# A change to a kernel

A Trainium2 kernel in Tile for eight cores. Each change is traced through the code before it is run; then its result is given, and at the end why.

## The inputs

From the reference program:

~~~python
kernel_name = 'mk_seq_postln_d1_jaxref_r8_a51fd0'
~~~

The reference program's inputs, by name, type and shape, before any split over the cores:

~~~text
L0_attn_x: bfloat16 [4, 1024, 128]
L0_attn_w_aq: bfloat16 [128, 8, 128]
L0_attn_w_ak: bfloat16 [128, 8, 128]
L0_attn_w_av: bfloat16 [128, 8, 128]
L0_attn_w_ao: bfloat16 [8, 128, 128]
L0_ffn_w1_w: bfloat16 [512, 128]
L0_ffn_w1_s: bfloat16 [512]
L0_ffn_w2_w: bfloat16 [512, 128]
L0_ffn_w2_s: bfloat16 [512]
L0_ffn_h1_w: bfloat16 [512, 512]
L0_ffn_h1_s: bfloat16 [512]
L0_ffn_h2_w: bfloat16 [512, 512]
L0_ffn_h2_s: bfloat16 [512]
L0_ffn_w3_w: bfloat16 [128, 512]
L0_ffn_w3_s: bfloat16 [128]
~~~

## The kernel

This version passes the check below.

~~~python
import numpy as np
import ml_dtypes
from contextlib import ExitStack
import concourse.bass as bass
from concourse import mybir
from concourse.libnrt import (
    PhysicalAddress,
    get_dma_mask_from_physical,
    logical_to_physical_core_id,
)
F32 = mybir.dt.float32
BF16 = mybir.dt.bfloat16
ACT = mybir.ActivationFunctionType
ALU = mybir.AluOpType
ENG = mybir.EngineType
NH = 4
T = 1024
EPS = 1e-5
ALL = ("core_a", "core_b", "hbm")
CHUNKS = {"W": (0, 4), "U": (4, 2), "V": (6, 2)}
def input_shard_spec():
    spec = {
        "L0_attn_x": (("core_a", "core_b"), None, None),
        "L0_attn_w_aq": (None, "hbm", None),
        "L0_attn_w_ak": (None, "hbm", None),
        "L0_attn_w_av": (None, "hbm", None),
        "L0_attn_w_ao": ("hbm", None, None),
    }
    for n in ("w1", "w2", "h1", "h2", "w3"):
        spec[f"L0_ffn_{n}_w"] = (ALL, None)
        spec[f"L0_ffn_{n}_s"] = (ALL,)
    return spec
def _tables():
    pos = np.arange(T, dtype=np.float64)
    freq = np.power(10000.0, -np.arange(64, dtype=np.float64) / 64)
    ang = freq[:, None] * pos[None, :]
    cos = np.cos(ang)
    sin = np.sin(ang)
    tab = np.zeros((128, 2, 2, 512), np.float64)
    for half in range(2):
        for row in (0, 64):
            tab[row : row + 64, half, 0] = cos[:, half * 512 : half * 512 + 512]
            tab[row : row + 64, half, 1] = sin[:, half * 512 : half * 512 + 512]
    pair = np.zeros((128, 2, 128))
    for r in range(8):
        for a in range(16):
            pair[r * 16 + a, 0, (r // 2) * 16 + a] = 1
            pair[r * 16 + a, 1, 64 + (r // 2) * 16 + a] = 1
    small = np.concatenate([np.eye(128), pair.reshape(128, 256)], axis=1)
    bf = ml_dtypes.bfloat16
    return np.ascontiguousarray(tab.reshape(128, 2048)).astype(bf), small.astype(bf)
def _score_tiles(q0, nq):
    tiles = []
    cur, width = [], 0
    off = [(J, max(0, J + 1 - q0)) for J in range(q0 + nq - 1)]
    for J, i0 in sorted(off, key=lambda p: p[1]):
        w = (nq - i0) * 128
        for t in tiles:
            if t[1] + w <= 512:
                t[0].append((J, i0, nq - i0, t[1]))
                t[1] += w
                break
        else:
            tiles.append([[(J, i0, nq - i0, 0)], w])
    diag = [(q0 + i, i, 1, i * 128) for i in range(nq)]
    if nq * 128 + tiles[-1][1] <= 512:
        short = tiles.pop()
        tiles.append([diag + [(J, i0, n, c + nq * 128) for J, i0, n, c in short[0]], nq * 128 + short[1]])
    else:
        tiles.append([diag, nq * 128])
    return tiles[-1:] + tiles[:-1]
def kernel(tc, ins, outs):
    nc = tc.nc
    out = outs[0]
    x = ins["L0_attn_x"]
    tab_np, small_np = _tables()
    tab_d = nc.inline_tensor(tab_np, name="rope_tab")
    small_d = nc.inline_tensor(small_np, name="small_tab")
    V, G = nc.vector, nc.gpsimd
    es = ExitStack()
    with es:
        const = es.enter_context(tc.tile_pool(name="const", bufs=1))
        work = es.enter_context(tc.tile_pool(name="work", bufs=2))
        dram = es.enter_context(tc.tile_pool(name="dram", bufs=1, space=bass.MemoryType.DRAM))
        ps_s = es.enter_context(tc.tile_pool(name="ps_s", bufs=2, space=bass.MemoryType.PSUM))
        ps_r = es.enter_context(tc.tile_pool(name="ps_r", bufs=4, space=bass.MemoryType.PSUM))
        rx, snd, fin, gat = {}, {}, {}, {}
        for c, (q0, nq) in CHUNKS.items():
            rx[c] = const.tile([128, nq, 128], BF16, name=f"rx{c}")
            snd[c] = const.tile([128, nq, 128], BF16, name=f"snd{c}")
        for g in range(2):
            fin[g] = const.tile([128, 2, 128], BF16, name=f"fin{g}")
            gat[g] = dram.tile([4, 512, 128], BF16, name=f"gat{g}")
        wmine = const.tile([128, 704], BF16, name="wmine")
        wall = const.tile([128, 8, 704], BF16, name="wall")
        cc = es.enter_context(
            tc.collective(
                replica_groups=[list(range(8))],
                shared_outs=[*(t[:] for t in rx.values()), *(t[:] for t in gat.values()), wall[:]],
                sems=6,
            )
        )
        sem_rx = dict(zip("WUV", cc.sems[0:3]))
        sem_gat = cc.sems[3:5]
        sem_w = cc.sems[5]
        small = const.tile([128, 384], BF16, name="small")
        tab = const.tile([128, 2, 2, 512], BF16, name="tab")
        xn = const.tile([128, 8, 128], BF16, name="xn")
        wq = const.tile([128, 512], BF16, name="wq")
        wk = const.tile([128, 512], BF16, name="wk")
        wv = const.tile([128, 512], BF16, name="wv")
        wo = const.tile([128, 4, 128], BF16, name="wo")
        w12 = const.tile([128, 128], BF16, name="w12")
        h12 = const.tile([128, 512], BF16, name="h12")
        w3n = const.tile([16, 512], BF16, name="w3n")
        s12 = const.tile([128, 1], BF16, name="s12")
        sh12 = const.tile([128, 1], BF16, name="sh12")
        s3 = const.tile([16, 1], BF16, name="s3")
        ident = small[:, 0:128]
        xr = x[0].rearrange("(k p) m -> p k m", p=128)
        col = lambda n: ins[f"L0_ffn_{n}_s"][:].rearrange("(p o) -> p o", o=1)
        nc.sync.dma_start(out=xn[:, 0:4], in_=xr[:, 0:4])
        nc.scalar.dma_start(out=wk[:], in_=ins["L0_attn_w_ak"][:].rearrange("m h d -> m (h d)"))
        nc.sync.dma_start(out=small[:, 0:128], in_=small_d[:, 0:128])
        nc.scalar.dma_start(out=wq[:], in_=ins["L0_attn_w_aq"][:].rearrange("m h d -> m (h d)"))
        nc.sync.dma_start(out=tab[:, 0], in_=tab_d[:, 0:1024])
        nc.sync.dma_start(out=wv[:], in_=ins["L0_attn_w_av"][:].rearrange("m h d -> m (h d)"))
        nc.sync.dma_start(out=wo[:], in_=ins["L0_attn_w_ao"][:].rearrange("h d m -> d h m"))
        nc.sync.dma_start(out=xn[:, 4:8], in_=xr[:, 4:8])
        nc.sync.dma_start(out=tab[:, 1], in_=tab_d[:, 1024:2048])
        nc.sync.dma_start(out=h12[0:64], in_=ins["L0_ffn_h1_w"][:])
        nc.sync.dma_start(out=h12[64:128], in_=ins["L0_ffn_h2_w"][:])
        nc.sync.dma_start(out=w12[0:64], in_=ins["L0_ffn_w1_w"][:])
        nc.sync.dma_start(out=w12[64:128], in_=ins["L0_ffn_w2_w"][:])
        nc.sync.dma_start(out=w3n[:], in_=ins["L0_ffn_w3_w"][:])
        nc.sync.dma_start(out=small[:, 128:384], in_=small_d[:, 128:384])
        warm = const.tile([128, 512], BF16, name="warm")
        V.memset(warm[:], 0.0)
        warm_f = const.tile([128, 1], F32, name="warm_f")
        nc.scalar.activation(out=warm_f[:], in_=warm[:, 0:1], func=ACT.Exp)
        mhalf = const.tile([128, 2, 1], F32, name="mhalf")
        G.memset(mhalf[:], -0.5)
        vp = const.tile([128, 8, 4, 130], BF16, name="vp")
        G.memset(vp[:, :, :, 128:130], 1.0)
        with nc.allow_non_contiguous_dma(reason="small scale vectors"):
            G.dma_start(out=s12[0:64], in_=col("w1"))
            G.dma_start(out=s12[64:128], in_=col("w2"))
            G.dma_start(out=sh12[0:64], in_=col("h1"))
            G.dma_start(out=sh12[64:128], in_=col("h2"))
            G.dma_start(out=s3[:], in_=col("w3"))
        def warmup(n):
            pt = ps_s.tile([128, 1024], F32, name="pwarm", tag="s")
            for _ in range(n):
                nc.tensor.matmul(pt[:, 0:512], lhsT=warm[:, 0:128], rhs=warm[:], start=True, stop=True)
        xT = const.tile([128, 1024], BF16, name="xT")
        rot = {
            kind: [const.tile([128, 2, 1024], BF16, name=f"{kind}r{p}") for p in range(2)] for kind in "qk"
        }
        weo = {kind: const.tile([128, 2, 2, 2, 64], BF16, name=f"weo{kind}") for kind in "kq"}
        for kind, raw in (("k", wk), ("q", wq)):
            w5 = raw[:].rearrange("m (p hh eo d) -> m p eo hh d", p=2, hh=2, eo=2)
            for p in range(2):
                V.tensor_copy(weo[kind][:, p], w5[:, p])
        wvT = const.tile([128, 512], BF16, name="wvT")
        wvo = const.tile([128, 512], BF16, name="wvo")
        def evac(eng, out, in_):
            if eng is V:
                V.tensor_copy(out, in_)
            else:
                nc.scalar.copy(out=out, in_=in_)
        def xpose(hf, eng):
            pt = ps_r.tile([128, 512], BF16, name="pt", tag="r")
            for k in range(4):
                nc.tensor.transpose(pt[:, k * 128 : k * 128 + 128], xn[:, hf * 4 + k, :], ident)
            evac(eng, xT[:, hf * 512 : hf * 512 + 512], pt[:])
        def rope(kind, p, hf, eng=None, eng2=None):
            rhs = xT[:, hf * 512 : hf * 512 + 512]
            ab = work.tile([128, 2, 512], BF16, name="ab", bufs=3)
            t = work.tile([128, 2, 2, 512], BF16, name="ropet", bufs=3)
            def part(eo):
                def go():
                    pr = ps_r.tile([128, 512], F32, name="pr", tag="r")
                    nc.tensor.matmul(
                        pr[:], lhsT=weo[kind][:, p, eo].rearrange("m a d -> m (a d)"), rhs=rhs, start=True, stop=True
                    )
                    evac(eng if eo == 0 else eng2, ab[:, eo, :], pr[:])
                    V.tensor_tensor(
                        out=t[:, eo],
                        in0=ab[:, eo, :].rearrange("p (o n) -> p o n", o=1).to_broadcast([128, 2, 512]),
                        in1=tab[:, hf],
                        op=ALU.mult,
                    )
                    if eo == 1:
                        dst = rot[kind][p]
                        c = slice(hf * 512, hf * 512 + 512)
                        V.tensor_tensor(out=dst[:, 0, c], in0=t[:, 0, 0], in1=t[:, 1, 1], op=ALU.subtract)
                        G.tensor_tensor(out=dst[:, 1, c], in0=t[:, 1, 0], in1=t[:, 0, 1], op=ALU.add)
                return go
            return [part(0), part(1)]
        def vprep():
            pt = ps_r.tile([128, 512], BF16, name="pt", tag="r")
            for h in range(4):
                nc.tensor.transpose(pt[:, h * 128 : h * 128 + 128], wv[:, h * 128 : h * 128 + 128], ident)
            nc.scalar.copy(out=wvT[:], in_=pt[:])
        def vprep2():
            pw = ps_r.tile([128, 512], F32, name="pw", tag="r")
            for h in range(4):
                nc.tensor.matmul(
                    pw[:, h * 128 : h * 128 + 128], lhsT=wvT[:, h * 128 : h * 128 + 128], rhs=wo[:, h, :], start=True, stop=True
                )
            nc.scalar.copy(out=wvo[:], in_=pw[:])
        def vproj(k, eng=None):
            def go():
                pv_ = ps_r.tile([128, 512], F32, name="pvp", tag="r")
                nc.tensor.matmul(pv_[:], lhsT=xT[:, k * 128 : k * 128 + 128], rhs=wvo[:], start=True, stop=True)
                evac(eng, vp[:, k, :, 0:128], pv_[:].rearrange("p (h d) -> p h d", h=4))
            return go
        w12s = const.tile([128, 128], BF16, name="w12s")
        h12s = const.tile([128, 512], BF16, name="h12s")
        w3s = const.tile([16, 512], BF16, name="w3s")
        def wscale():
            V.tensor_scalar(out=w12s[:], in0=w12[:], scalar1=s12[:], scalar2=None, op0=ALU.mult)
            for dst, src, sc in ((h12s, h12, sh12), (w3s, w3n, s3)):
                V.tensor_scalar(
                    out=dst[:].rearrange("p (k R j) -> p k R j", k=4, R=8),
                    in0=src[:].rearrange("p (R k j) -> p k R j", k=4, R=8),
                    scalar1=sc[:],
                    scalar2=None,
                    op0=ALU.mult,
                )
        def wpose():
            pt = ps_r.tile([128, 704], BF16, name="ptw", tag="r")
            nc.tensor.transpose(pt[:, 0:128], w12s[:], ident)
            for k in range(4):
                nc.tensor.transpose(pt[:, 128 + k * 128 : 256 + k * 128], h12s[:, k * 128 : k * 128 + 128], ident)
            for k in range(4):
                nc.tensor.transpose(pt[:, 640 + k * 16 : 656 + k * 16], w3s[:, k * 128 : k * 128 + 128], small[0:16, 0:16])
            V.tensor_copy(wmine[:].rearrange("p (j n) -> p n j", j=16), pt[:].rearrange("p (n j) -> p n j", j=16))
            inc = cc.remote_dma_broadcast_einops(wall[:], wmine[:], remote_sem=sem_w, repeat="R p n -> S p R n")
            cc.wait_inc(sem_w, inc, acquire=[wall[:]])
        wallv = wall[:].rearrange("p R (j n) -> p n (R j)", j=16)
        def w_l1(which, c):
            return wallv[:, which * 4 + c, :]
        def w_h(which, k, c):
            return wallv[:, 8 + k * 8 + which * 4 + c, :]
        def w_o(k):
            return wallv[:, 40 + k, :]
        acc = {c: const.tile([128, nq, 128], F32, name=f"acc{c}") for c, (q0, nq) in CHUNKS.items()}
        def attn(c, p):
            q0, nq = CHUNKS[c]
            tiles = _score_tiles(q0, nq)
            P = work.tile([128, 4, 2, 512], BF16, name="P", bufs=2)
            qr, kr = rot["q"][p], rot["k"][p]
            where = {}
            spieces = []
            for n, (items, width) in enumerate(tiles):
                for J, i0, ni, o in items:
                    for i in range(ni):
                        where[J, i0 + i] = (n, o + i * 128)
                def score(n=n, items=items, width=width):
                    ps = ps_s.tile([128, 2, 512], F32, name="ps", tag="s")
                    for J, i0, ni, o in items:
                        for eo in range(2):
                            for hh in range(2):
                                rows = slice(hh * 64, hh * 64 + 64)
                                qc = (q0 + i0) * 128
                                nc.tensor.matmul(
                                    ps[:, hh, o : o + ni * 128],
                                    lhsT=kr[rows, eo, J * 128 : J * 128 + 128],
                                    rhs=qr[rows, eo, qc : qc + ni * 128],
                                    start=(eo == 0),
                                    stop=(eo == 1),
                                )
                    nc.scalar.activation(
                        out=P[:, n, :, 0:width], in_=ps[:, :, 0:width], func=ACT.Exp, scale=1.0 / 128
                    )
                    if n == 0:
                        dg = P[:, n, :, 0 : nq * 128].rearrange("p h (b i) -> p h b i", i=128)
                        G.affine_select(
                            out=dg,
                            in_=dg,
                            pattern=[[0, 2], [0, nq], [1, 128]],
                            compare_op=ALU.is_ge,
                            fill=0.0,
                            base=0,
                            channel_multiplier=-1,
                        )
                spieces.append(score)
            def pvpart(hh, i0):
                def go():
                    pv = ps_r.tile([128, 2, 256], F32, name="pv", tag="r")
                    h = 2 * p + hh
                    for s in range(2):
                        last = q0 + i0 + s
                        for J in range(last + 1):
                            n, o = where[J, i0 + s]
                            nc.tensor.matmul(
                                pv[:, s, 0:129],
                                lhsT=P[:, n, hh, o : o + 128],
                                rhs=vp[:, J, h, 0:129],
                                start=(J == 0),
                                stop=(J == last),
                            )
                    rinv = work.tile([128, 2, 1], F32, name="rinv")
                    V.reciprocal(rinv[:], pv[:, :, 128:129])
                    tmp = work.tile([128, 2, 128], F32, name="tmp", bufs=3)
                    V.tensor_tensor(
                        out=tmp[:], in0=pv[:, :, 0:128], in1=rinv[:].to_broadcast([128, 2, 128]), op=ALU.mult
                    )
                    ac = acc[c][:, i0 : i0 + 2, :]
                    if h == 0:
                        V.scalar_tensor_tensor(
                            out=ac, in0=xn[:, q0 + i0 : q0 + i0 + 2, :], scalar=0.5, in1=tmp[:], op0=ALU.mult, op1=ALU.add
                        )
                    elif h == 3:
                        V.tensor_tensor(out=snd[c][:, i0 : i0 + 2, :], in0=ac, in1=tmp[:], op=ALU.add)
                    else:
                        G.tensor_tensor(out=ac, in0=ac, in1=tmp[:], op=ALU.add)
                return go
            return spieces, [pvpart(hh, i0) for hh in range(2) for i0 in range(0, nq, 2)]
        def a2a(c):
            inc = cc.remote_dma_broadcast_einops(
                rx[c][:], snd[c][:], remote_sem=sem_rx[c], rearrange="R (S a) k m -> S (R a) k m"
            )
            cc.wait_inc(sem_rx[c], inc, acquire=[rx[c][:]])
        def layernorm(src, dst, nt):
            st = work.tile([128, 2, 6], F32, name="st")
            mv = work.tile([128, 2, 2], F32, name="mv")
            for t in range(nt):
                V.bn_stats(out=st[:, t, :], in_=src[:, t, :])
                V.bn_aggr(out=mv[:, t, :], in_=st[:, t, :])
            ve = work.tile([128, 2, 1], F32, name="ve")
            V.tensor_scalar(out=ve[:, 0:nt], in0=mv[:, 0:nt, 1:2], scalar1=EPS, scalar2=None, op0=ALU.add)
            rstd = work.tile([128, 2, 1], F32, name="rstd")
            G.tensor_tensor(out=rstd[:, 0:nt], in0=ve[:, 0:nt], in1=mhalf[:, 0:nt], op=ALU.pow)
            for t in range(nt):
                V.tensor_scalar(
                    out=dst[:, t, :], in0=src[:, t, :], scalar1=mv[:, t, 0:1], scalar2=rstd[:, t, :], op0=ALU.subtract, op1=ALU.mult
                )
        def ffn(c):
            q0, nq = CHUNKS[c]
            nt = nq // 2
            N = nt * 128
            S = {}
            def f_in():
                p1 = ps_r.tile([128, nt, 128], F32, name="p1", tag="r")
                rv = rx[c][:].rearrange("p (t o) m -> p t o m", o=2)
                for o in range(2):
                    nc.tensor.matmul(
                        p1[:], lhsT=small[:, 128 + o * 128 : 256 + o * 128], rhs=rv[:, :, o, :], start=(o == 0), stop=(o == 1)
                    )
                S["y"] = work.tile([128, nt, 128], BF16, name=f"y{c}")
                layernorm(p1, S["y"], nt)
            def f_t():
                pt = ps_r.tile([128, N], BF16, name="pt", tag="r")
                for t in range(nt):
                    nc.tensor.transpose(pt[:, t * 128 : t * 128 + 128], S["y"][:, t, :], ident)
                S["yT"] = work.tile([128, N], BF16, name=f"yT{c}")
                V.tensor_copy(S["yT"][:], pt[:])
                S["h"] = work.tile([128, 4, N], BF16, name=f"h0{c}")
            kk = 4 // nt
            parts = 2 if c == "V" else 1
            step = kk // parts
            def f_l1(k0):
                def go():
                    ab = ps_s.tile([128, 2, kk, N], F32, name="pab", tag="s")
                    for h in range(parts):
                        for which in range(2):
                            for k in range(h * step, h * step + step):
                                nc.tensor.matmul(
                                    ab[:, which, k, :], lhsT=w_l1(which, k0 + k), rhs=S["yT"][:], start=True, stop=True
                                )
                    for h in range(parts):
                        ks = slice(h * step, h * step + step)
                        th = work.tile([128, step, N], F32, name=f"th{step}")
                        nc.scalar.activation(out=th[:], in_=ab[:, 0, ks], func=ACT.Tanh, scale=0.5)
                        V.scalar_tensor_tensor(out=th[:], in0=th[:], scalar=1.0, in1=ab[:, 0, ks], op0=ALU.add, op1=ALU.mult)
                        V.scalar_tensor_tensor(
                            out=S["h"][:, k0 + h * step : k0 + h * step + step, :],
                            in0=th[:],
                            scalar=0.5,
                            in1=ab[:, 1, ks],
                            op0=ALU.mult,
                            op1=ALU.mult,
                        )
                return go
            def f_h(which):
                def go():
                    ph = ps_s.tile([128, 4, N], F32, name="ph", tag="s")
                    hn = work.tile([128, 4, N], BF16, name=f"h{which + 1}{c}")
                    w = 4 // parts
                    def first(o, k):
                        return k == 0 and (parts == 1 or o == 0)
                    def end(o, k):
                        return k == 3 and (parts == 1 or o == 3)
                    for kh in range(parts):
                        for o in range(4):
                            for k in range(kh * w, kh * w + w):
                                nc.tensor.matmul(
                                    ph[:, o, :], lhsT=w_h(which, k, o), rhs=S["h"][:, k, :], start=first(o, k), stop=end(o, k)
                                )
                    for oh in range(parts):
                        os_ = slice(oh * w, oh * w + w)
                        nc.scalar.activation(out=hn[:, os_], in_=ph[:, os_], func=ACT.Gelu)
                    S["h"] = hn
                return go
            def f_out():
                po = ps_r.tile([128, nt, 128], F32, name="po", tag="r")
                for t in range(nt):
                    for k in range(4):
                        nc.tensor.matmul(
                            po[:, t, :], lhsT=S["h"][:, k, t * 128 : t * 128 + 128], rhs=w_o(k), start=(k == 0), stop=(k == 3)
                        )
                z = work.tile([128, nt, 128], F32, name=f"z{c}")
                V.tensor_tensor(out=z[:], in0=po[:], in1=S["y"][:], op=ALU.add)
                if c == "W":
                    layernorm(z, fin[0], nt)
                    gather(0)
                else:
                    layernorm(z, fin[1][:, "UV".index(c) : "UV".index(c) + 1, :], 1)
                    if c == "V":
                        gather(1)
            return [f_in, f_t, *[f_l1(k0) for k0 in range(0, 4, kk)], f_h(0), f_h(1), f_out]
        def gather(g):
            sem = sem_gat[g]
            for arm in tc.SwitchCoreId([ENG.Pool, ENG.SP]):
                r = arm.logical % 8
                dst_phys = logical_to_physical_core_id(arm.logical - r, arm.node_id_4, trn_type="TRN2")
                pa = PhysicalAddress.from_phys(dst_phys, node_id=arm.node_id_4)
                mask = get_dma_mask_from_physical(arm.pa.phys, dst_phys)
                dv = gat[g][:].rearrange("b (t o c a) m -> c o b a t m", t=2, o=2, c=8, a=16)[r]
                cc.remote_dma(
                    dv, fin[g][:], remote_sem=sem, pid=pa.pnc, routing_id=pa.rid, dma_engine_mask=mask
                )
                if r == 0:
                    total = 0
                    for rr in range(8):
                        sp = logical_to_physical_core_id(arm.logical + rr, arm.node_id_4, trn_type="TRN2")
                        total += bin(get_dma_mask_from_physical(sp, dst_phys)).count("1")
                    cc.wait_inc(sem, total, acquire=[gat[g][:]])
                    ov = out[:, g * 512 : g * 512 + 512, :].rearrange("b (s r) m -> s b (r m)", s=16)
                    iv = gat[g][:].rearrange("b (s r) m -> s b (r m)", s=16)
                    nc.sync.dma_start(out=ov, in_=iv)
        def run(*fs):
            for f in fs:
                f()
        warmup(6)
        xpose(0, None)
        ropes = {(k, p, hf): rope(k, p, hf, None, V if p else None) for hf in range(2) for p in range(2) for k in "kq"}
        (sw0, pw0), (sw1, pw1) = attn("W", 0), attn("W", 1)
        (su0, pu0), (su1, pu1) = attn("U", 0), attn("U", 1)
        (sv0, pv0), (sv1, pv1) = attn("V", 0), attn("V", 1)
        fw, fu, fv = ffn("W"), ffn("U"), ffn("V")
        vps = [vproj(k, (None, V)[k in (5, 7)]) for k in range(8)]
        R = ropes
        run(*R["k", 0, 0], *R["q", 0, 0])
        xpose(1, None)
        vprep()
        run(*R["k", 0, 1])
        vprep2()
        run(R["q", 0, 1][0], sw0[0], R["q", 0, 1][1], vps[0], sw0[1], vps[1], sw0[2], vps[2], vps[3])
        run(R["k", 1, 0][0], su0[0], pw0[0], R["k", 1, 0][1], vps[4], su0[1], pw0[1], R["q", 1, 0][0], su0[2])
        run(R["q", 1, 0][1], vps[5], pw0[2], pw0[3], sw1[0], pu0[0], R["k", 1, 1][0], sw1[1], pu0[1], R["k", 1, 1][1])
        run(sw1[2], sv0[0], vps[6], pw1[0], R["q", 1, 1][0], sv0[1], pw1[1], R["q", 1, 1][1], vps[7], pw1[2], sv0[2], pw1[3])
        a2a("W")
        run(sv0[3], pv0[0], su1[0], wscale, wpose, su1[1], pv0[1], su1[2])
        with tc.manual_schedule(engines={ENG.PE}):
            run(sv1[0], pu1[0], fw[0], sv1[1], pu1[1])
            a2a("U")
            run(sv1[2], fw[1], fw[2], sv1[3], fw[3], pv1[0], fu[0])
            with tc.high_priority():
                run(pv1[1])
                a2a("V")
            run(fw[4], fu[1], fu[2])
            with tc.high_priority():
                fv[0]()
            run(fw[5])
            with tc.high_priority():
                run(*fv[1:3])
            run(fu[3], fw[6], fu[4])
            with tc.high_priority():
                run(fv[3])
            run(fu[5])
            with tc.high_priority():
                run(*fv[4:6])
~~~

## The check

Each version is built for the chip and then run in the instruction-level simulator with its race detector on. The run must end, and the outputs must be finite and agree with the reference within bounds. A version can fail by a data race, a semaphore race, a deadlock, NaN or inf, wrong values, a read of memory that it has not written, or a refusal by the build. The simulator fills memory that was never written with NaN and refuses most reads of bytes that still belong to an earlier tile. Tile gives a tile its slot at its first write; tiles of one tag take their slots in the order in which the code first writes them, while other ready work may be reordered; a deadlock over slots is found when the kernel is built. The race detector takes semaphore waits and drains, with what follows from them, as order. Queue order serves between TensorE's matmuls and transposes, except in the row-tile case below; on another engine it does not order a compute instruction's write after an earlier compute instruction's read, whatever the distance. It also counts as data races, when nothing orders them, two engines on one PSUM bank and 32-partition quadrant, reads included; two matmuls from different row tiles of one tiling mode into one bank and quadrant; and two Pool instructions in which different Q7 cores both read or both write the same 16 partitions, the cores being counted from each operand's start partition. A wait on an engine's compute instruction covers its earlier compute instructions. Most reads of SBUF or PSUM bytes last written under another tensor's name are refused, padding included.

## Change 1, to the kernel above

~~~diff
--- before.py
+++ after.py
@@ -173,7 +173,7 @@
             for k in range(4):
                 nc.tensor.transpose(pt[:, k * 128 : k * 128 + 128], xn[:, hf * 4 + k, :], ident)
             evac(eng, xT[:, hf * 512 : hf * 512 + 512], pt[:])
-        def rope(kind, p, hf, eng=None, eng2=None):
+        def rope(kind, p, hf, eng=None, eng2=None, add=G):
             rhs = xT[:, hf * 512 : hf * 512 + 512]
             ab = work.tile([128, 2, 512], BF16, name="ab", bufs=3)
             t = work.tile([128, 2, 2, 512], BF16, name="ropet", bufs=3)
@@ -194,7 +194,7 @@
                         dst = rot[kind][p]
                         c = slice(hf * 512, hf * 512 + 512)
                         V.tensor_tensor(out=dst[:, 0, c], in0=t[:, 0, 0], in1=t[:, 1, 1], op=ALU.subtract)
-                        G.tensor_tensor(out=dst[:, 1, c], in0=t[:, 1, 0], in1=t[:, 0, 1], op=ALU.add)
+                        add.tensor_tensor(out=dst[:, 1, c], in0=t[:, 1, 0], in1=t[:, 0, 1], op=ALU.add)
                 return go
             return [part(0), part(1)]
         def vprep():
@@ -315,7 +315,7 @@
                     elif h == 3:
                         V.tensor_tensor(out=snd[c][:, i0 : i0 + 2, :], in0=ac, in1=tmp[:], op=ALU.add)
                     else:
-                        G.tensor_tensor(out=ac, in0=ac, in1=tmp[:], op=ALU.add)
+                        (V if c == "V" and h == 2 else G).tensor_tensor(out=ac, in0=ac, in1=tmp[:], op=ALU.add)
                 return go
             return spieces, [pvpart(hh, i0) for hh in range(2) for i0 in range(0, nq, 2)]
         def a2a(c):
@@ -444,30 +444,35 @@
         def run(*fs):
             for f in fs:
                 f()
-        warmup(6)
-        xpose(0, None)
-        ropes = {(k, p, hf): rope(k, p, hf, None, V if p else None) for hf in range(2) for p in range(2) for k in "kq"}
-        (sw0, pw0), (sw1, pw1) = attn("W", 0), attn("W", 1)
-        (su0, pu0), (su1, pu1) = attn("U", 0), attn("U", 1)
-        (sv0, pv0), (sv1, pv1) = attn("V", 0), attn("V", 1)
-        fw, fu, fv = ffn("W"), ffn("U"), ffn("V")
-        vps = [vproj(k, (None, V)[k in (5, 7)]) for k in range(8)]
-        R = ropes
-        run(*R["k", 0, 0], *R["q", 0, 0])
-        xpose(1, None)
-        vprep()
-        run(*R["k", 0, 1])
-        vprep2()
-        run(R["q", 0, 1][0], sw0[0], R["q", 0, 1][1], vps[0], sw0[1], vps[1], sw0[2], vps[2], vps[3])
-        run(R["k", 1, 0][0], su0[0], pw0[0], R["k", 1, 0][1], vps[4], su0[1], pw0[1], R["q", 1, 0][0], su0[2])
-        run(R["q", 1, 0][1], vps[5], pw0[2], pw0[3], sw1[0], pu0[0], R["k", 1, 1][0], sw1[1], pu0[1], R["k", 1, 1][1])
-        run(sw1[2], sv0[0], vps[6], pw1[0], R["q", 1, 1][0], sv0[1], pw1[1], R["q", 1, 1][1], vps[7], pw1[2], sv0[2], pw1[3])
-        a2a("W")
-        run(sv0[3], pv0[0], su1[0], wscale, wpose, su1[1], pv0[1], su1[2])
         with tc.manual_schedule(engines={ENG.PE}):
-            run(sv1[0], pu1[0], fw[0], sv1[1], pu1[1])
+            R = {
+                (k, p, hf): rope(k, p, hf, None, V if p and k == "k" else None, G if k == "k" or p else V)
+                for hf in range(2)
+                for p in range(2)
+                for k in "kq"
+            }
+            (sw0, pw0), (sw1, pw1) = attn("W", 0), attn("W", 1)
+            (su0, pu0), (su1, pu1) = attn("U", 0), attn("U", 1)
+            (sv0, pv0), (sv1, pv1) = attn("V", 0), attn("V", 1)
+            fw, fu, fv = ffn("W"), ffn("U"), ffn("V")
+            vps = [vproj(k, (None, V)[k in (0, 1)]) for k in range(8)]
+            warmup(7)
+            xpose(0, None)
+            run(*R["k", 0, 0], *R["q", 0, 0])
+            xpose(1, None)
+            vprep()
+            run(*R["k", 0, 1])
+            vprep2()
+            run(sw0[0], *R["q", 0, 1], sw0[1], sw0[2], vps[0], vps[1], vps[2], vps[3])
+            run(su0[0], pw0[0], R["k", 1, 0][0], su0[1], pw0[1], R["k", 1, 0][1], pw0[2], su0[2], R["q", 1, 0][0])
+            run(pw0[3], sv0[0], R["q", 1, 0][1], vps[4], pu0[0], sv0[1], vps[5], R["k", 1, 1][0], pu0[1])
+            run(sw1[0], R["k", 1, 1][1], vps[6], sw1[1], R["q", 1, 1][0], sw1[2], vps[7], pw1[0], pw1[1])
+            run(sv0[2], R["q", 1, 1][1], pw1[2], pw1[3], sv0[3])
+            a2a("W")
+            wscale()
+            run(su1[0], pv0[0], su1[1], wpose, pv0[1], su1[2], sv1[0], pu1[0], fw[0], sv1[1], pu1[1])
             a2a("U")
-            run(sv1[2], fw[1], fw[2], sv1[3], fw[3], pv1[0], fu[0])
+            run(sv1[2], fw[1], sv1[3], fw[2], pv1[0], fw[3], fu[0])
             with tc.high_priority():
                 run(pv1[1])
                 a2a("V")
~~~

### Trace

1. The hunks in order.
   - `rope` gains `add=G`. The `dst[:, 1, c]` write of `rot[kind][p]` runs on that engine.
   - In `pvpart`, the accumulate into `acc["V"]` at h == 2 moves from Pool to VectorE.
   - The driver places everything, warmup and `xpose` included, under `manual_schedule(engines={ENG.PE})`. `ropes` becomes `R`, with eng2 and add chosen per key. `warmup(6)` becomes 7. `vps` evacuates k 0 and 1 on VectorE instead of 5 and 7.
   - The calls to `sw0`, `su0`, `sv0`, `sw1`, `su1`, `pw0`, `pw1`, `pu0`, `pv0`, `vps`, `R`, `wscale` and `wpose` are reordered. This touches `rot`, `vp`, `P` (2 slots), tags "s" (2) and "r" (4), `ab` and `ropet` (3).
   - The tail before `a2a("V")` swaps `fw[2]` with `sv1[3]` and `fw[3]` with `pv1[0]`.

2. The add on VectorE. `in0=t[:, 1, 0], in1=t[:, 0, 1]` are bf16 in SBUF and both start at partition 0. The output is bf16 in SBUF. Both inputs share a quadrant, so the hang that the Trainium skill describes under VectorE (two SBUF inputs starting in different quadrants) does not arise. For key (q, 0, hf) add is V, otherwise G. Tile sees a RAW on `t` either way and orders it. Legal.

3. The acc move. `ac` is F32 in SBUF with in0 = out, and `tmp` is F32 in SBUF; both start at partition 0. For chunk V the h == 1 add stays on G, h == 2 goes to V, and h == 3 on V reads `ac`. Each step reads the previous write of `ac`, and the tile's access history gives the edges. This closes on `in0=ac, in1=tmp[:]`.

4. Evacuation engines. `(None, V)[k in (0, 1)]` gives None or V, and `evac(None, ...)` takes the `nc.scalar.copy` branch. In `rope`, eng2 is V only for p=1 and kind k. Both engines may read PSUM, and the bf16 destination lies in SBUF. Nothing illegal.

5. Is `rot` complete before the scores? W has q0=0, nq=4, so off = J 0,1,2 with i0 1,2,3 and widths 384, 256, 128. Sorted: tile [J0 384], then J1 256 in a new tile, then J2 128 joins J0 to make 512. The diagonal is 512 wide, and 512+256 > 512, so it stands alone. That makes three tiles, all with columns below 512. `sw0[0]` before `*R["q", 0, 1]` therefore needs only k00 and q00, already run. U has q0=4: off J0..J3 at 256, J4 at 128. Tiles are [J0,J1], [J2,J3], [J4]+diag, so three. `su0[0]` reads k and q half 1, which `*R["k", 0, 1]` and `*R["q", 0, 1]` wrote. V has q0=6: J0..J5 at 256, J6 at 128, so four tiles; `sv0[0]` likewise comes after both halves. `sw1[0]` needs k10 and q10; `R["q", 1, 0][1]` is one line earlier. `su1[0]` needs k11 and q11; `R["q", 1, 1][1]` precedes it. All are written.

6. P slots. First writes run sw0[0], su0[0], sv0[0], sw1[0], su1[0], sv1[0]. W0 and U0 take the two slots. V0 needs W0 released: its last reader `pw0[3]` stands directly before `sv0[0]`. W1 needs U0 released: `pu0[1]` stands directly before `sw1[0]`. U1 comes while V0 still has readers `pv0[0]` and `pv0[1]`, but W1's last reader `pw1[3]` is past, so a slot is free. V1 follows `pv0[1]`. With slots drawn from the free pool there is no cycle here.

7. PSUM slots. Each "s" tile is written and drained by a single score, warmup or ffn closure. Each "r" tile is likewise evacuated inside its own closure, except that `f_in` uses `p1` through `layernorm`, also inside it. No later PE step is needed to free an earlier slot. `ab` and `ropet` span two closures, but ropes start and end one at a time in this order. The manual PE order makes no ring from these.

8. Now `vp` against its readers. Its writers are `G.memset(vp[:, :, :, 128:130], 1.0)` and `evac(eng, vp[:, k, :, 0:128], ...)` in `vproj(k)`. The reader is `rhs=vp[:, J, h, 0:129]` for J in `range(last + 1)`, with last = q0 + i0 + s.
   - pw0[0]: i0=0, last 0 and 1. pw0[1]: last 2 and 3. `vps[0]` to `vps[3]` ran on the sw0 line. Good.
   - pu0[0]: nq=2, so the list holds (hh 0, i0 0) and (hh 1, i0 0). For pu0[0], s=0 gives last 4 and s=1 gives last 5, so J reaches 5.

9. Has `vps[5]` run before pu0[0]? The new line reads `run(pw0[3], sv0[0], R["q", 1, 0][1], vps[4], pu0[0], sv0[1], vps[5], ...)`. `vps[4]` is before it, but `vps[5]` comes two places after. The old code ran `vps[5]` ahead of `pu0[0]` on its line. The s=1, J=5 matmul therefore reads `vp[:, 5, 0, 0:129]` when only column 128 has been written, by the memset. Columns 0..127 of block 5 have no earlier writer.

10. Could scheduling rescue it? Dependencies follow the traced order: the later `vps[5]` copy becomes a WAR behind this read, so it cannot overtake. PE is also held to code order. The `vp` tile is allocated once in `const`, so its slot is valid, and no other tile's name covers those bytes. The bytes hold the simulator's NaN fill. If the read itself is not stopped, pv[:, 1, 0:128] turns NaN, then tmp, then acc["U"].

11. The remaining places. pu0[1] comes after `vps[5]`. pv0[0] needs J up to 7, and `vps[6]` and `vps[7]` ran on the sw1 line. `wscale` precedes `wpose`. `fw[1]` precedes `fw[2]`, and `fw[2]` precedes `fw[3]`. `a2a("W")` follows `pw1[3]`. These hold.

12. Weighing. One fault is certain on every schedule: pu0[0] reads block 5 of `vp` before `vps[5]` writes it. It arises from program order rather than timing, so no race is reported for it, and no slot cycle was found to stop the build earlier. The remaining doubt is the label: the first event is a read of never-written memory, and its symptom is NaN. The forecast names the read, with NaN as the near alternative.

Verdict before the run: it reads memory that it has not written, or goes out of bounds (chance of passing: 3 in 100).

### Result

The version read memory that it had not written, or went out of bounds.

~~~text
concourse.bass_interp.WorkerFailure: Worker process crashed during simulation: 1 (exit code 1), 2 (exit code 1), 3 (exit code 1), 4 (exit code 1), 5 (exit code 1), 6 (exit code 1), 7 (exit code 1), 8 (exit code 1)
Worker 1 raised RuntimeError: Attempt to read data for sbuf tensor vp_157 (id: 32) accessed memory that's partially uninitialized
(The other workers' errors are in this exception's `raised`, and on stderr.)
~~~

## Trying a fix

Steps 8 to 10 found it: worker 1's partially uninitialized `vp_157` (id 32) is `vp`, whose block 5 `pu0[0]` reads at s=1, J=5 with only columns 128 and 129 written. `vps[5]` must precede it, so the repair moves that one call.

~~~diff
--- before.py
+++ after.py
@@ -466,5 +466,5 @@
             run(sw0[0], *R["q", 0, 1], sw0[1], sw0[2], vps[0], vps[1], vps[2], vps[3])
             run(su0[0], pw0[0], R["k", 1, 0][0], su0[1], pw0[1], R["k", 1, 0][1], pw0[2], su0[2], R["q", 1, 0][0])
-            run(pw0[3], sv0[0], R["q", 1, 0][1], vps[4], pu0[0], sv0[1], vps[5], R["k", 1, 1][0], pu0[1])
+            run(pw0[3], sv0[0], R["q", 1, 0][1], vps[4], vps[5], pu0[0], sv0[1], R["k", 1, 1][0], pu0[1])
             run(sw1[0], R["k", 1, 1][1], vps[6], sw1[1], R["q", 1, 1][0], sw1[2], vps[7], pw1[0], pw1[1])
             run(sv0[2], R["q", 1, 1][1], pw1[2], pw1[3], sv0[3])
~~~

Blocks 0 to 5 of `vp` are now written before `pu0[0]`, and blocks 6 and 7 before `pv0[0]`. The moved closure takes and evacuates one "r" tile by itself, so it adds no slot cycle; the order of `P`, `ab` and `ropet` first writes is unchanged. Scores still follow their rope halves. What remains is a race hidden behind the early read, and the recount of the order shows none. Chance of passing: 90 in 100.

The patched version passed the check.

The run confirms the reordering: with `vps[5]` ahead of `pu0[0]` the read is no longer refused, and the check ends clean with `P` still at two slots. The patched version was not run on a chip. The patch cures the fault. It gives up only the placing of `vps[5]` behind `pu0[0]` and `sv0[1]`; the rest of the change stays, and no other reader of `vp` needs mending.

## Why change 1 failed

A block of `vp` must be written by code that stands before its reader, since dependencies follow the traced order and a later copy can only be ordered behind the read. In the first passing kernel `vps[5]` stood ahead of `pw0[2]` and `pu0[0]`.

A chip would be harmed too (not run). TensorE would multiply by leftover SBUF bytes in block 5, which would enter `acc["U"]` with no error raised.

The trace in hindsight. The forecast was right, and by the real cause. Steps 8 and 9 decided it.

Step 7 is false in "Each "s" tile is written and drained by a single score, warmup or ffn closure". `warmup` only writes `pwarm`, and nothing reads or drains it, though its slot still frees after the last matmul.

The message settles the doubt left in step 12: the read itself was refused, before any NaN was reported. Step 6 argued that two `P` slots suffice, and the patched version bears that out by passing with `bufs=2`. The trace named no second fault, and the patched run showed none.

To carry over. When projection closures are reordered against the attention closures that use them, compute the highest key block each consumer reads (`q0 + i0 + s`) and check that the closure writing that block comes earlier in the code. A ones column set in advance by a memset does not make the block written.
